# A change to a kernel

A Trainium2 kernel in raw Bass. Each change is traced through the code before it is run; then its result is given, and at the end why.

## The inputs

From the reference program:

~~~python
kernel_name = 'mk_decoder_postln_d2_seqx_r8_329c3f'
~~~

The reference program's inputs, by name, type and shape:

~~~text
x: float32 [32, 128, 128]
ctx_1024: float32 [32, 120, 128]
mask_1x1xSxS2_fk1: float32 [1, 1, 128, 120]
mask_Bx1xSxS2_ff0: float32 [32, 1, 128, 120]
L0_attn_Wq: float32 [128, 128]
L0_attn_Wk: float32 [128, 128]
L0_attn_Wv: float32 [128, 128]
L0_attn_Wc: float32 [128, 128]
L0_attn_terrace_mix: float32 [64]
L0_attn_index_decays: float32 [16, 64]
L0_attn_mega_decays: float32 [16]
L0_xattn_Wq: float32 [128, 128]
L0_xattn_bq: float32 [128]
L0_xattn_Wk: float32 [128, 128]
L0_xattn_bk: float32 [128]
L0_xattn_Wv: float32 [128, 128]
L0_xattn_bv: float32 [128]
L0_xattn_Wo: float32 [128, 128]
L0_xattn_bo: float32 [128]
L0_ffn_router_w: float32 [128, 8]
L0_ffn_w1: float32 [8, 128, 352]
L0_ffn_v1: float32 [8, 128, 352]
L0_ffn_w2: float32 [8, 352, 128]
L0_ffn_bias: float32 [128]
L1_attn_w_qkv: float32 [384, 128]
L1_attn_w_conv1: float32 [128]
L1_xattn_wq: float32 [128, 16, 8]
L1_xattn_wk: float32 [128, 16, 8]
L1_xattn_wv: float32 [128, 16, 8]
L1_xattn_wo: float32 [16, 8, 128]
L1_ffn_weight: float8_e4m3fn [128, 128]
L1_ffn_weight_scale: float32 []
L1_ffn_bias: float32 [128]
~~~

## The kernel

This version passes the check below. Parts that the changes do not touch are left out, as marked.

~~~python
from contextlib import ExitStack
import numpy as np
import concourse.bass as bass
from concourse import mybir
ALU = mybir.AluOpType
ACT = mybir.ActivationFunctionType
AX = mybir.AxisListType
F32 = mybir.dt.float32
F16 = mybir.dt.float16
I32 = mybir.dt.int32
U8 = mybir.dt.uint8
NSEQ, S, D, S2 = 32, 128, 128, 120
H, DH, SEG = 16, 8, 64
NB = 4
NG = NSEQ // NB
NJ, NQ = 4, 4
TERM = 32
NE, FF = 8, 352
CH = [(e, q, min(128, FF - 128 * q)) for e in range(NE) for q in range(3)]
# ... lines 20 to 24 left out
LAST = NG + 3
# ... lines 26 to 28 left out
assert len(_places) == len(CH)
# ... lines 30 to 35 left out
DEEP = 6
PBUF = 4
WQ, WK, WV, WO = range(4)
def reach(eng, sem, value):
    if isinstance(value, int) and value <= 0:
        return
    eng.wait_ge(sem, value)
def slot_at(i, p):
# ... lines 44 to 48 left out
    if not isinstance(i, int):
        return st, b, i - late, STEPS * i - 10 + p, (p + 2) % STEPS
    if not 0 <= i - late < NG:
        return None
    k = sum(0 <= t - l < NG for t in range(i + 1) for q, (_, _, l) in enumerate(POSITIONS) if t < i or q < p)
    return st, b, i - late, k, k % STEPS
def slot_before(i, p, count):
    while count:
# ... lines 57 to 59 left out
        count -= slot_at(i, p) is not None
    return slot_at(i, p)
def i_has_no_step(i, p):
    return isinstance(i, int) and STEPS * i + p < 0
def others_of(i):
    if not isinstance(i, int):
        return i - 1, i - 2, i - 3, i - 4
    return [i - late if 0 <= i - late < NG else None for late in (1, 2, 3, 4)]
def program(eng, step):
# ... lines 69 to 71 left out
    with eng.Fori(FIRST_FULL, NG) as i:
        for p in range(STEPS):
            step(i, p)
    for i in range(NG, LAST + 1):
        for p in range(STEPS if i < LAST else TAIL):
            step(i, p)
def decoder(nc, x_d, ctx_d, mask0_d, mask1_d, w_d, bias_d, terrace_d, decay_d, mega_d, rw_d, w1_d, v1_d,
            w2_d, conv_d, w8_d, wscale_d, ident_d, causal_d, block_d, lower_d, out_d):
    with ExitStack() as ctx:
# ... lines 81 to 90 left out
        pA, pB, pY = ps("pA"), ps("pB"), ps("pY")
        ident = sb("ident", [128, 128])
# ... lines 93 to 120 left out
        xc = sb("xc", [128, NB, 128])
# ... lines 122 to 136 left out
        P = sb("P", [128, PBUF, NJ, NQ, 128])
# ... lines 138 to 168 left out
        dacc = sb("dacc", [128, NB, 128])
        facc = sb("facc", [128, NB, 128])
# ... lines 171 to 174 left out
        dT = sb("dT", [128, NB, 128])
# ... lines 176 to 202 left out
        s_gate, s_val, s_gelu, s_h, s_y2, s_yw, s_acc = (sem(n) for n in (
            "s_gate", "s_val", "s_gelu", "s_h", "s_y2", "s_yw", "s_acc"))
        s_gst, s_gmv, s_gve, s_grs, s_gln = ({s: sem(f"s_{n}{s}") for s in "CDF"}
                                             for n in ("gst", "gmv", "gve", "grs", "gln"))
        s_dpe, s_ddve, s_dact = sem("s_dpe"), sem("s_ddve"), sem("s_dact")
# ... lines 208 to 216 left out
        DPE, DDVE, DACT = 11, 18, 4
        FDVE = 10
        @block.sync
        def _(sp):
            def load_x(n):
                reach(sp, s_ln["A"], NB * n)
                sp.dma_start(x0[:], x_d[bass.ds(n * NB, NB)].rearrange("b t d -> t b d")).then_inc(s_x, 16)
            def load_ctxB(n):
                reach(sp, s_ln["B"], NB * n)
                sp.dma_start(ctxB[0:S2], ctx_d[bass.ds(n * NB, NB)].rearrange("b t d -> t b d")).then_inc(s_ctxB, 16)
            def load_E(n, last):
                if last:
                    sp.wait_ge(s_xT, last[3] + 1)
                sp.dma_start(ctxE[0:S2], ctx_d[bass.ds(n * NB, NB)].rearrange("b t d -> t b d")).then_inc(s_ctxE, 16)
                if last:
                    sp.wait_ge(s_max, 4 * last[3] + 4)
                sp.dma_start(mask1[:], mask1_d[bass.ds(n * NB, NB)].rearrange("b o t m -> t (b o) m")).then_inc(s_mask1, 16)
            def store(n):
                sp.wait_ge(s_gln["F"], NB * n + NB)
# ... lines 236 to 238 left out
            for dst, src in (
                (ident[:], ident_d), (causal[:], causal_d), (mix[0:SEG, 0:1], terrace_d), (mix[SEG:128, 0:1], terrace_d),
# ... lines 241 to 261 left out
            with sp.Fori(FIRST_FULL, NG - 1) as i:
# ... lines 263 to 266 left out
            load_ctxB(NG - 1)
            for i in range(NG - 1, LAST + 1):
                store(i - 4)
                if i < NG + 2:
                    load_E(i - 2, slot_at(i, E_LAST))
            sp.wait_ge(s_out, 16 * NG)
        n_const = 16 * 14
        @block.tensor
        def _(pe):
            pe.wait_ge(s_const, n_const)
            pe.wait_ge(s_w, 32)
            pe.matmul(pY[:, 0:1], w[:, 12, :], conv[:], start=True, stop=True).then_inc(s_setup_pe, 1)
# ... lines 279 to 281 left out
            def front_xT(slot):
# ... lines 283 to 288 left out
                else:
                    pe.wait_ge(s_gln["D"], n * NB + (b + 1))
                    pe.wait_ge(s_ctxE, (n + 1) * 16)
                reach(pe, s_splitT_ev, k)
                last = pe.transpose(pM[:, 0:128], x_of[st][:, b, :], ident[:])
                if st != "A":
                    last = pe.transpose(pM[:, 128:256], (ctxB if st == "B" else ctxE)[:, b, :], ident[:])
                last.then_inc(s_xT, 1)
            def front_proj(slot):
# ... lines 298 to 301 left out
                if st == "A":
                    pe.matmul(pM[:, 0:384], xcT[:, 0, :], wr[:, 0:384], start=True, stop=True)
                    last = pe.matmul(pM[:, 384:448], w[:, base + WQ, :], xcT[:, 0, SEG:128], start=True, stop=True)
                else:
                    pe.matmul(pM[:, 0:128], xcT[:, 0, :], w[:, base + WQ, :], start=True, stop=True)
                    last = pe.matmul(pM[:, 128:384], xcT[:, 1, :], wr[:, (base + WK) * 128:(base + WO) * 128],
                                     start=True, stop=True)
                last.then_inc(s_proj, 1)
            def scores_split(slot):
# ... lines 311 to 315 left out
                for r in range(2):
                    for g in range(NQ):
                        c = (r * NQ + g) * 128
                        last = pe.transpose(m16[:, c:c + 128],
                                            split[:, u % 2, r, NQ * g:NQ * g + NQ].rearrange("p j t d -> p (j t d)"),
                                            ident16[:])
                last.then_inc(s_splitT, 1)
            def scores(slot, j):
# ... lines 324 to 326 left out
                reach(pe, s_max, 4 * k + (j - 1))
                r0 = TERM * j
                for g in range(NQ):
                    last = pe.matmul(pS[j % 2][:, 128 * g:128 * g + mw(st)], splitT[r0:r0 + 24, u % 2, 0, g, :],
                                     splitT[r0:r0 + 24, u % 2, 1, g, 0:mw(st)], start=True, stop=True)
                last.then_inc(s_score, 1)
            def probs_T(slot, j):
                st, b, n, k, u = slot
                pe.wait_ge(s_exp, 4 * k + (j + 1))
                reach(pe, s_PTl, 4 * k + j)
                for g in range(NQ):
                    last = pe.transpose(pT[0:mw(st), 128 * g:128 * g + 128], P[:, u % PBUF, j, g, 0:mw(st)], ident[:])
                last.then_inc(s_PT, 1)
            def values(slot):
# ... lines 341 to 343 left out
                reach(pe, s_res, k)
                for h in range(H):
# ... lines 346 to 349 left out
                    last = pe.matmul(o, lo, vh[0:mw(st), u % DEEP, h, :], start=False, stop=True)
                last.then_inc(s_pv, 1)
            def back_pcs(slot):
# ... lines 353 to 358 left out
                for h in range(H):
# ... lines 360 to 363 left out
                    last = pe.matmul(pO[:, h:h + 1], lo, carry_h[:, h:h + 1], start=False, stop=True)
                last.then_inc(s_pcs, 1)
            def back_kv(slot):
                st, b, n, k, u = slot
                if st != "A":
                    return
                pe.wait_ge(s_vp, 2 * (n * NB + (b + 1)))
                pe.matmul(pO[:, 0:128], qk32[0:SEG, u % DEEP, 1, :], vp[:], start=True, stop=True)
                pe.matmul(pO[SEG:128, 128:128 + H], ones[0:SEG, 0:SEG], pcs[:], start=True, stop=True).then_inc(s_kv, 1)
            def back_lin(slot):
                st, b, n, k, u = slot
                if st != "A":
                    return
                pe.wait_ge(s_kvm, 2 * (n * NB + (b + 1)))
                pe.matmul(pO[SEG:128, 0:128], qT32[:, u % DEEP, :], kvm[:], start=True, stop=True).then_inc(s_lin, 1)
            def back_yT(slot):
                st, b, n, k, u = slot
                pe.wait_ge(s_yo, k + 1)
                if st == "A":
                    pe.wait_ge(s_y, n * NB + (b + 1))
                pe.transpose(pO[:, 0:128], yo[:, u % 2, :], ident[:]).then_inc(s_yT, 1)
            def back_out(slot):
                st, b, n, k, u = slot
                pe.wait_ge(s_yT_ev, k + 1)
                pe.matmul(pO[:, 0:128], yT[:], w[:, wbase[st] + WO, :], start=True, stop=True).then_inc(s_proj_out, 1)
            def ffn_xT(n):
                pe.wait_ge(s_ln["B"], NB * (n + 1))
                reach(pe, s_fdve, FDVE * (n - 3) + 9)
                for b in range(NB):
                    last = pe.transpose(pA[:, 128 * b:128 * b + 128], xb[:, b, :], ident[:])
                last.then_inc(s_gT, 1)
            def ffn_router(n):
                pe.wait_ge(s_gT_ev, 2 * n + 1)
                if isinstance(n, int) and n == 0:
                    pe.wait_ge(s_ffn_w, 16 * 3)
                    pe.wait_ge(s_ffn_split, 8)
                for b in range(NB):
                    last = pe.matmul(pY[:, NE * b:NE * b + NE], gT32[:, b, :], rw[:], start=True, stop=True)
                last.then_inc(s_rt, 1)
            def ffn_out(n, c):
                e, q, m = CH[c]
                pe.wait_ge(s_h, n * len(CH) + (c + 1))
                if q == 0:
                    if e == 0:
                        pe.wait_ge(s_rt_dve, RTD * n + 1)
                    else:
                        pe.wait_ge(s_yw, NE * n + e)
                for b in range(NB):
                    last = pe.matmul(pY[:, 128 * b:128 * b + 128], Hh[0:m, c % 2, 128 * b:128 * b + 128],
                                     w2[0:m, e, q, :], start=(q == 0 and b == 0), stop=(q == 2),
                                     skip_group_check=True)
                last.then_inc(s_y2, 1)
            def ffn_chunk(n, c):
                e, q, m = CH[c]
                for bank, hi, lo, done, free in ((pA, w1h, w1l, s_gate, s_gelu), (pB, v1h, v1l, s_val, s_h)):
                    if c == 0:
                        pe.wait_ge(s_gT_ev, 2 * n + 2)
                        pe.wait_ge(s_gTl, n + 1)
                        if bank is pB:
                            reach(pe, s_ddve, DDVE * n)
                    else:
                        pe.wait_ge(free, n * len(CH) + c)
                    fs = slice(128 * q, 128 * q + m)
                    pe.matmul(bank[0:m, :], hi[:, e, fs], gTh[:], start=True, stop=False)
                    pe.matmul(bank[0:m, :], hi[:, e, fs], gTl[:], start=False, stop=False)
                    pe.matmul(bank[0:m, :], lo[:, e, fs], gTh[:], start=False, stop=True).then_inc(done, 1)
                if c >= 1:
                    ffn_out(n, c - 1)
            def agent(n, part):
                def each(out, lhs, rhs):
                    for b in range(NB):
                        last = pe.matmul(out(b), lhs(b), rhs(b), start=True, stop=True)
                    last.then_inc(s_dpe, 1)
                needs = {2: None, 3: 1, 4: 3, 5: 6, 6: 7, 7: 8, 8: 9, 9: 12, 10: 13, 11: 14}
                col = lambda b: pY[:, b:b + 1]
# ... lines 439 to 445 stand in the diff
                    pe.wait_ge(s_dact, DACT * n + 1)
                else:
                    pe.wait_ge(s_ddve, DDVE * n + needs[part])
                if part == 2:
                    each(col, lambda b: dT[:, b, :], lambda b: u_col[:])
                elif part == 3:
                    each(col, lambda b: xc[:, b, :], lambda b: dcol[:, 0, b:b + 1])
                elif part == 4:
                    pe.matmul(pY[0:NB, 0:128], dcol[:, 1, :], w[:, 13, :], start=True, stop=True).then_inc(s_dpe, 1)
                elif part == 5:
                    pe.matmul(pY[:, 0:NB], drow[:, 1, :], ident[0:NB, 0:NB], start=True, stop=True).then_inc(s_dpe, 1)
                elif part == 6:
                    pe.matmul(pY[:, 0:NB], w[:, 14, :], dcol[:, 2, :], start=True, stop=True).then_inc(s_dpe, 1)
                elif part == 7:
                    each(col, lambda b: dT[:, b, :], lambda b: dcol[:, 3, b:b + 1])
                elif part == 8:
                    pe.transpose(pY[0:NB, 0:128], dcol[:, 4, :], ident[:]).then_inc(s_dpe, 1)
                elif part == 9:
                    pe.matmul(pY[:, 0:NB], drow[:, 3, :], ident[0:NB, 0:NB], start=True, stop=True).then_inc(s_dpe, 1)
                elif part == 10:
                    each(col, lambda b: xc[:, b, :], lambda b: dcol[:, 5, b:b + 1])
                elif part == 11:
                    each(lambda b: pB[:, 128 * b:128 * b + 128],
# ... lines 469 to 474 stand in the diff
            def fp8_product(n):
                pe.wait_ge(s_fact, n + 1)
                for b in range(NB):
                    last = pe.matmul(pA[:, 128 * b:128 * b + 128], f16T[:, b, :], w8[:], start=True, stop=True)
                last.then_inc(s_fpe, 1)
            def between(i, p, place):
                nC, nD, _, nF = others_of(i)
                ending = nD if p <= 2 else nC
                at = (p, place)
                if nD is not None:
                    if at == (2, 0):
                        ffn_out(nD, len(CH) - 1)
                    if at in AGENT_PE:
# ... lines 488 to 496 stand in the diff
                        ffn_xT(nC)
                    if at == (5, 3):
                        ffn_router(nC)
                if ending is not None:
                    for c in CHUNKS_AT.get(at, ()):
                        ffn_chunk(ending, c)
            def step(i, p):
                f, g, v, b = (slot_at(i, p - lag) for lag in (0, 1, 3, 4))
                early = b and b[0] != "A"
                if g: scores_split(g)
                if v: probs_T(v, 0)
                if b: values(b)
                if f: front_xT(f)
                between(i, p, 0)
                if g:
                    scores(g, 0)
                    scores(g, 1)
# ... lines 514 to 531 stand in the diff
        def _(act):
            for dst, src in (
                (w[:, 4:16, :], w_d[4:16].rearrange("m p c -> p m c")), (conv[:], conv_d),
                (block_diag[:], block_d), (lower[:], lower_d), (rw[:], rw_d),
                (w8raw[:], w8_d), (wscale[:], wscale_d.partition_broadcast(128)),
            ):
                act.dma_start(dst, src).then_inc(s_w if dst.shape == w[:, 4:16, :].shape else s_const, 16)
            act.wait_ge(s_const, n_const)
            act.activation(mix[:, 1:2], mix[:, 0:1], ACT.Exp, scale=-1.0).then_inc(s_setup_act, 1)
            act.activation(decay[:], decay[:], ACT.Exp).then_inc(s_setup_act, 1)
            act.activation(mega[:], mega[:], ACT.Exp, scale=float(SEG)).then_inc(s_setup_act, 1)
            act.activation(ident16[:], ident[:], ACT.Copy).then_inc(s_setup_act, 1)
            def front_xT(slot):
                st, b, n, k, u = slot
                act.wait_ge(s_xT, k + 1)
                reach(act, s_proj, k)
                width = 1 if st == "A" else 2
                act.activation(xcT[:, 0:width, :], pM[:, 0:128 * width].rearrange("p (a c) -> p a c", a=width),
                               ACT.Copy).then_inc(s_xT_ev, 1)
            def front_proj(slot):
                st, b, n, k, u = slot
                if st == "B":
                    return
                act.wait_ge(s_proj, k + 1)
                reach(act, s_proj_out, k - DEEP + 1)
                act.activation(qk32[:, u % DEEP].rearrange("p a c -> p (a c)"), pM[:, 0:256], ACT.Copy)\
                    .then_inc(s_proj_ev, 1)
                act.activation(v32[:, u % DEEP, :], pM[:, 256:384], ACT.Copy).then_inc(s_proj_ev, 1)
                if st == "A":
                    act.activation(qT32[:, u % DEEP, :], pM[:, 384:448], ACT.Copy).then_inc(s_qT_ev, 1)
            def scores_split(slot):
                st, b, n, k, u = slot
                act.wait_ge(s_splitT, k + 1)
                reach(act, s_score, 4 * k - 4)
                act.activation(splitT[:, u % 2].rearrange("p r g c -> p (r g c)"), m16, ACT.Copy)\
                    .then_inc(s_splitT_ev, 1)
            def exp(slot, j):
                st, b, n, k, u = slot
                act.wait_ge(s_shift, 4 * k + (j + 1))
                t = P[:, u % PBUF, j, :, 0:mw(st)]
                act.activation(t, t, ACT.Exp).then_inc(s_exp, 1)
            def probs_hi(slot, j):
                st, b, n, k, u = slot
                act.wait_ge(s_PT, 4 * k + (j + 1))
                if j == 0:
                    reach(act, s_pv, k - 1)
                act.activation(PTh[0:mw(st), u % 2, j, :, :], pT[0:mw(st), :].rearrange("p (g l) -> p g l", g=NQ), ACT.Copy)\
                    .then_inc(s_PTh, 1)
            def carry_hi(slot):
                st, b, n, k, u = slot
                if st != "A":
                    return
                act.wait_ge(s_exp, 4 * k + 4)
                reach(act, s_pcs, n * NB + (b - 1))
                act.activation(pch[:, b % 2, 0:H, :], P[0:SEG, u % PBUF, :, :, 0:SEG].rearrange("p j g c -> p (j g) c"),
                               ACT.Copy).then_inc(s_pch, 1)
            def back_yT(slot):
                st, b, n, k, u = slot
                act.wait_ge(s_yT, k + 1)
                act.activation(yT[:], pO[:, 0:128], ACT.Copy).then_inc(s_yT_ev, 1)
            def ffn_xT(n):
                act.wait_ge(s_gT, n + 1)
                act.activation(gT32[:].rearrange("p b c -> p (b c)"), pA[:], ACT.Copy).then_inc(s_gT_ev, 1)
                act.activation(gTh[:], pA[:], ACT.Copy).then_inc(s_gT_ev, 1)
            def ffn_router(n):
                act.wait_ge(s_rt_dve, RTD * n + 3)
                act.activation(rt[:, 2], rt[:, 1], ACT.Exp).then_inc(s_rt_exp, 1)
            def ffn_chunk(n, c):
                e, q, m = CH[c]
                act.wait_ge(s_gate, n * len(CH) + (c + 1))
                if c >= 2:
                    act.wait_ge(s_h, n * len(CH) + (c - 1))
# ... lines 604 to 610 stand in the diff
            def agent_exp(n, dve_step, row, stat):
                act.wait_ge(s_ddve, DDVE * n + dve_step)
                act.activation(drow[:, row, :], pY[0:NB, 0:128], ACT.Exp, bias=dstat[:, stat:stat + 1],
                               accum_out=dstat[:, stat + 1:stat + 2]).then_inc(s_dact, 1)
            def fp8_xT(n):
                act.wait_ge(s_fpe, 2 * n + 1)
                act.activation(f16T[:].rearrange("p b c -> p (b c)"), pA[:], ACT.Copy).then_inc(s_fact, 1)
            def between(i, p, place):
                nC, nD, _, nF = others_of(i)
                ending = nD if p <= 2 else nC
                at = (p, place)
                if nD is not None:
                    for part in AGENT_PE.get(at, ()):
                        if part == 1: agent_xT(nD)
# ... lines 625 to 631 stand in the diff
                        ffn_xT(nC)
                    if at == (6, 1):
                        ffn_router(nC)
                if ending is not None:
                    for c in CHUNKS_AT.get(at, ()):
                        ffn_chunk(ending, c)
            def step(i, p):
                f, g, m, v, b = (slot_at(i, p - lag) for lag in (0, 1, 2, 3, 4))
                early = b and b[0] != "A"
                if g: scores_split(g)
                if v: probs_hi(v, 0)
                if f: front_xT(f)
                between(i, p, 0)
                if m: exp(m, 0)
                if early: back_yT(b)
                if v: probs_hi(v, 1)
                if m: exp(m, 1)
# ... lines 649 to 659 stand in the diff
            m16 = pM[:].bitcast(F16)
            program(act, step)
        @block.gpsimd
        def _(pool):
            for t in (ctxB, ctxE, split, vl, pch, pcl):
                pool.memset(t[:], 0.0)
            pool.memset(vh[:], 1.0)
            pool.memset(half[:], -0.5)
            pool.memset(ones[:], 1.0).then_inc(s_setup_pool, 1)
            pool.wait_ge(s_const, n_const)
            def carry_pool(c):
                pool.tensor_tensor(idle_pool[:, c:c + 1], half[:, 0:1], half[:, 0:1], ALU.add)
            def halves(out, in_):
                return pool.tensor_scalar(out, in_, 1.0, 1.0, ALU.mult, ALU.mult)
            def front_split(slot):
                st, b, n, k, u = slot
                pool.wait_ge(s_proj_ev, 2 * k + 2)
                reach(pool, s_splitT, k - 1)
                carry_pool(0)
                qk = qk32[:, u % DEEP].rearrange("p r (h d) -> p r h d", h=H)
                v = v32[:, u % DEEP].rearrange("p (h d) -> p h d", h=H)
                t = split[:, u % 2]
                halves(t[:, :, :, 0, :], qk)
                halves(t[:, 0, :, 1, :], qk[:, 0])
                halves(t[:, 1, :, 2, :], qk[:, 1]).then_inc(s_hi, 1)
                halves(vh[:, u % DEEP, :, 0:DH], v).then_inc(s_vhi, 1)
                pool.wait_ge(s_hi, k + 1)
                pool.tensor_tensor(t[:, 0, :, 2, :], qk[:, 0], t[:, 0, :, 0, :], ALU.subtract)
                pool.tensor_tensor(t[:, 1, :, 1, :], qk[:, 1], t[:, 1, :, 0, :], ALU.subtract).then_inc(s_split, 1)
                pool.wait_ge(s_vhi, k + 1)
                pool.tensor_tensor(vl[:, u % DEEP, :, 0:DH], v, vh[:, u % DEEP, :, 0:DH], ALU.subtract)\
                    .then_inc(s_vsplit, 1)
            def shift(slot, j):
                st, b, n, k, u = slot
                pool.wait_ge(s_max, 4 * k + (j + 1))
                t = P[:, u % PBUF, j, :, 0:mw(st)]
                pool.tensor_tensor(t, t, smax[:, u % PBUF, j, :].unsqueeze(2).to_broadcast([128, NQ, mw(st)]),
                                   ALU.subtract).then_inc(s_shift, 1)
            def carry_lo(slot):
                st, b, n, k, u = slot
# ... lines 700 to 714 left out
                t = ffn_buf[:].rearrange("p a b c -> p (a b c)")[:, 0:NE * FF]
                pool.wait_ge(s_wtmp, 16 * (a + 1))
                flat = lambda w: w[:].rearrange("p e f -> p (e f)")
                halves(flat(hi), t).then_inc(s_ffn_split, 2)
                pool.wait_ge(s_ffn_split, 4 * a + 2)
                pool.tensor_tensor(flat(lo), t, flat(hi), ALU.subtract).then_inc(s_ffn_split, 2)
            def ffn_start(n):
                pool.wait_ge(s_gT_ev, 2 * n + 2)
                pool.tensor_tensor(gTl[:], gT32[:].rearrange("p b c -> p (b c)"), gTh[:], ALU.subtract)\
                    .then_inc(s_gTl, 1)
            def ffn_acc(n):
                reach(pool, s_gln["C"], NB * n)
                pool.tensor_tensor(acc[:], xb[:], bias[:, 4, :].unsqueeze(1).to_broadcast([128, NB, 128]), ALU.add)\
                    .then_inc(s_acc, 1)
            def ffn_add(n, e):
                pool.wait_ge(s_acc, (NE + 1) * n + (e + 1))
                pool.wait_ge(s_yw, NE * n + (e + 1))
                pool.tensor_tensor(acc[:], acc[:], yw[:, e % 2], ALU.add).then_inc(s_acc, 1)
            def fp8_copy(n):
                pool.wait_ge(s_ln["E"], NB * (n + 1))
                reach(pool, s_fdve, FDVE * n)
                carry_pool(1)
                halves(xf[:].rearrange("p b c -> p (b c)"), xe[:].rearrange("p b c -> p (b c)")).then_inc(s_fcopy, 1)
            def fp8_scaled(n):
                pool.wait_ge(s_fdve, FDVE * n + 3)
                pool.tensor_tensor(fq[:, 0], xf[:], fsc[:, 2, :].unsqueeze(2).to_broadcast([128, NB, 128]), ALU.mult)\
                    .then_inc(s_fpool, 1)
            def fp8_round(n):
                pool.wait_ge(s_fdve, FDVE * n + 5)
                pool.tensor_tensor(fq[:, 0], fq[:, 0], fq[:, 1], ALU.add).then_inc(s_fpool, 1)
                pool.wait_ge(s_fpool, 3 * n + 2)
                pool.tensor_tensor(fq[:, 2], fq[:, 0], fq[:, 1], ALU.subtract).then_inc(s_fpool, 1)
            def between(i, p, place):
                nC, nD, nCopy, nF = others_of(i)
                ending = nD if p <= 2 else nC
                at = (p, place)
                if isinstance(i, int) and i == 0 and place == 0:
                    if p == 4: split_weights(w1h, w1l, 0)
                    if p == 9: split_weights(v1h, v1l, 1)
                if nD is not None:
# ... lines 755 to 761 stand in the diff
                if nF is not None:
                    if at == (0, 2):
                        fp8_scaled(nF)
                    if at == (1, 2):
                        fp8_round(nF)
                    if at == (4, 2):
                        group_rstd("F", nF)
                if nC is not None:
                    if at == (5, 2):
                        ffn_start(nC)
                    if at == (6, 1):
                        ffn_acc(nC)
                if ending is not None:
                    for c in CHUNKS_AT.get(at, ()):
                        if c > 0 and c % 3 == 0:
                            ffn_add(ending, c // 3 - 1)
            def step(i, p):
                f, g, v, b = (slot_at(i, p - lag) for lag in (0, 1, 3, 4))
                between(i, p, 0)
                if g:
                    shift(g, 0)
                    shift(g, 1)
                between(i, p, 1)
                if f: front_split(f)
                between(i, p, 2)
                if g:
                    shift(g, 2)
                    shift(g, 3)
                if b: back_rstd(b)
                between(i, p, 3)
                if v: carry_lo(v)
            program(pool, step)
        @block.vector
        def _(dve):
            def carry_dve(c):
                dve.memset(idle[:, c:c + 1], 0.0)
            done_setup = [0]
            def step(ins):
                done_setup[0] += 1
# ... lines 801 to 828 left out
            step(dve.tensor_copy(u_col[:], pY[:, 0:1]))
            def front_proj(slot):
# ... lines 831 to 834 left out
                reach(dve, s_proj_out, k - DEEP + 1)
# ... lines 836 to 838 left out
            def scores(slot, j, old=None):
# ... lines 840 to 842 left out
                if j == 0:
                    reach(dve, s_PTl, 4 * (k - PBUF + 1))
# ... lines 845 to 850 left out
                for g in range(NQ):
                    last = dve.tensor_tensor_reduce(P[:, u % PBUF, j, g, 0:m], pS[j % 2][:, 128 * g:128 * g + m], mask,
                                                    1.0, -3e38, ALU.add, ALU.max, smax[:, u % PBUF, j, g:g + 1])
                last.then_inc(s_max, 1)
            def probs_lo(slot, j):
                st, b, n, k, u = slot
                dve.wait_ge(s_PTh, 4 * k + (j + 1))
                if j == 0:
                    reach(dve, s_pv, k - 1)
# ... lines 860 to 863 left out
            def back_y(slot):
# ... lines 865 to 876 left out
                last = dve.tensor_tensor(yo[:, i, :].rearrange("p (h d) -> p h d", h=H), oview()[:, :, 0:DH],
                                         rz[:, i, :].unsqueeze(2).to_broadcast([128, H, DH]), ALU.mult)
                last.then_inc(s_yo, 1)
# ... lines 880 to 891 left out
            def back_kvm(slot):
                st, b, n, k, u = slot
                if st != "A":
                    return
                dve.wait_ge(s_kv, n * NB + (b + 1))
                dve.tensor_scalar(rsum[SEG:128, :], pO[SEG:128, 128:128 + H], EPS, None, ALU.add)\
                    .then_inc(s_kvm, 1)
                dve.tensor_tensor(kvm[:], pO[:, 0:128], block_diag[:], ALU.mult).then_inc(s_kvm, 1)
                na = n * NB + b
                dve.wait_ge(s_kvm, 2 * na + 1)
                dve.reciprocal(rsum[SEG:128, :], rsum[SEG:128, :]).then_inc(s_lin_ev, 1)
                dve.wait_ge(s_lin_ev, 3 * na + 1)
                dve.tensor_scalar(rsum[SEG:128, :], rsum[SEG:128, :], mix[SEG:128, 3:4], None, ALU.mult)\
                    .then_inc(s_lin_ev, 1)
            def back_ylin(slot):
                st, b, n, k, u = slot
                if st != "A":
                    return
                na = n * NB + b
                dve.wait_ge(s_lin_ev, 3 * na + 2)
                dve.wait_ge(s_lin, na + 1)
                dve.tensor_tensor(ylin[SEG:128, :].rearrange("p (h d) -> p h d", h=H),
                                  pO[SEG:128, 0:128].rearrange("p (h d) -> p h d", h=H),
                                  rsum[SEG:128, :].unsqueeze(2).to_broadcast([SEG, H, DH]), ALU.mult)\
                    .then_inc(s_lin_ev, 1)
                dve.wait_ge(s_lin_ev, 3 * na + 3)
                dve.tensor_tensor(yo[SEG:128, u % 2, :], yo[SEG:128, u % 2, :], ylin[SEG:128, :], ALU.add)\
                    .then_inc(s_y, 1)
            def back_res(slot):
                st, b, n, k, u = slot
                i = u % 2
                dve.wait_ge(s_proj_out, k + 1)
                dve.tensor_tensor(res[:, i, :], pO[:, 0:128], x_of[st][:, b, :], ALU.add).then_inc(s_res, 1)
                dve.wait_ge(s_res, k + 1)
                if st == "B":
                    dve.tensor_tensor(res[:, i, :], res[:, i, :], bias[:, 3, :], ALU.add).then_inc(s_resb, 1)
                    dve.wait_ge(s_resb, n * NB + (b + 1))
                dve.bn_stats(st6[:, i, :], res[:, i, :]).then_inc(s_st, 1)
                dve.wait_ge(s_st, k + 1)
                carry_dve(2)
                dve.bn_aggr(mv[:, i, :], st6[:, i, :]).then_inc(s_mv, 1)
                dve.wait_ge(s_mv, k + 1)
                dve.tensor_scalar(ve[:, i:i + 1], mv[:, i, 1:2], EPS, None, ALU.add).then_inc(s_ve, 1)
            def last_norm(slot):
# ... lines 936 to 938 left out
                if st == "E":
                    reach(dve, s_fcopy, n)
                if st == "B":
                    reach(dve, s_acc, (NE + 1) * (n - 1) + 1)
                    reach(dve, s_gT, n)
                dve.tensor_scalar(dst_of[st][:, b, :], res[:, i, :], mv[:, i, 0:1], rstd[:, i:i + 1],
                                  ALU.subtract, ALU.mult).then_inc(s_ln[st], 1)
            def group_stats(s, n, src):
                for b in range(NB):
                    dve.bn_stats(gst[s][:, b, :], src[:, b, :]).then_inc(s_gst[s], 1)
                dve.wait_ge(s_gst[s], NB * n + NB)
                carry_dve(3)
                for b in range(NB):
                    dve.bn_aggr(gmv[s][:, b, :], gst[s][:, b, :]).then_inc(s_gmv[s], 1)
                dve.wait_ge(s_gmv[s], NB * n + NB)
                dve.tensor_scalar(gve[s][:], gmv[s][:, :, 1], EPS, None, ALU.add).then_inc(s_gve[s], 1)
# ... lines 955 to 962 left out
            def router_logits(n):
                dve.wait_ge(s_rt, n + 1)
                router_step(n, 1, dve.tensor_copy(rt[:, 0].rearrange("p b e -> p (b e)"), pY[:, 0:NB * NE]))
# ... lines 966 to 980 left out
            def router_gates(n):
                above = lower[:, NE * NE:].unsqueeze(1).to_broadcast([128, NB, NE])
                dve.tensor_reduce(rt[:, 4], rt64[:, 1], AX.X, ALU.add)
                router_step(n, 9, dve.tensor_reduce(rt[:, 5], rt64[:, 1].rearrange("p b a c -> p b c a"), AX.X, ALU.add))
                router_step(n, 10, dve.tensor_tensor(rt[:, 6], rt[:, 4], rt[:, 5], ALU.subtract))
                router_step(n, 11, dve.tensor_tensor(rt[:, 6], rt[:, 6], above, ALU.add))
                router_step(n, 12, dve.scalar_tensor_tensor(out=rt[:, 7], in0=rt[:, 6], scalar=1.5, in1=rt[:, 3],
                                                            op0=ALU.is_lt, op1=ALU.mult))
            def ffn_weigh(n, e):
                dve.wait_ge(s_y2, n * len(CH) + 3 * (e + 1))
                if e >= 2:
                    dve.wait_ge(s_acc, (NE + 1) * n + e)
                dve.tensor_tensor(yw[:, e % 2], pY[:].rearrange("p (b c) -> p b c", b=NB),
                                  rt[:, 7, :, e].unsqueeze(2).to_broadcast([128, NB, 128]), ALU.mult)\
                    .then_inc(s_yw, 1)
            def ffn_chunk(n, c):
                e, q, m = CH[c]
                dve.wait_ge(s_gelu, n * len(CH) + (c + 1))
                dve.wait_ge(s_val, n * len(CH) + (c + 1))
                if c >= 2:
                    dve.wait_ge(s_y2, n * len(CH) + (c - 1))
                dve.tensor_tensor(Hh[0:m, c % 2, :], pB[0:m, :], G[0:m, c % 2, :], ALU.mult).then_inc(s_h, 1)
                if q == 0 and e >= 1:
                    ffn_weigh(n, e - 1)
            def agent(n, part):
                def step(number, ins):
                    ins.then_inc(s_ddve, 1)
                    dve.wait_ge(s_ddve, DDVE * n + number)
                def product(i):
                    dve.wait_ge(s_dpe, DPE * n + i)
                def exped(i):
                    dve.wait_ge(s_dact, DACT * n + i)
                if part == 2:
                    product(2)
                    step(1, dve.tensor_scalar(dcol[:, 0, :], pY[:, 0:NB], float(D) ** -0.5, None, ALU.mult))
                    step(2, dve.tensor_tensor(dcol[:, 7, :], dcol[:, 0, :], dcol[:, 0, :], ALU.subtract))
                elif part == 3:
                    product(3)
                    step(3, dve.tensor_copy(dcol[:, 1, :], pY[:, 0:NB]))
                elif part == 4:
                    product(4)
                    step(4, dve.tensor_reduce(dstat[:, 0:1], pY[0:NB, 0:128], AX.X, ALU.max, negate=True))
                elif part == "softmax c":
                    exped(3)
                    step(5, dve.reciprocal(dstat[:, 1:2], dstat[:, 1:2]))
                    step(6, dve.tensor_scalar(drow[:, 1, :], drow[:, 0, :], dstat[:, 1:2], None, ALU.mult))
                elif part in (5, 6, 7):
                    product(part)
                    step(part + 2, dve.tensor_copy(dcol[:, part - 3, :], pY[:, 0:NB]))
                elif part == 8:
                    product(8)
                    step(10, dve.tensor_reduce(dstat[:, 2:3], pY[0:NB, 0:128], AX.X, ALU.max, negate=True))
                elif part == "softmax n":
                    exped(4)
                    step(11, dve.reciprocal(dstat[:, 3:4], dstat[:, 3:4]))
                    step(12, dve.tensor_scalar(drow[:, 3, :], drow[:, 2, :], dstat[:, 3:4], None, ALU.mult))
                elif part in (9, 10):
                    product(part)
                    step(part + 4, dve.tensor_copy(dcol[:, part - 4, :], pY[:, 0:NB]))
                elif part == 11:
                    product(11)
                    for b in range(NB):
# ... lines 1043 to 1050 stand in the diff
            def fp8_scale(n):
                dve.wait_ge(s_fcopy, n + 1)
                fp8_step(n, 1, dve.tensor_reduce(fsc[:, 0, :], xf[:], AX.X, ALU.max, apply_absolute_value=True))
                fp8_step(n, 2, dve.tensor_scalar(fsc[:, 1, :], fsc[:, 0, :], 1e-12, 1.0 / 448.0, ALU.max, ALU.mult))
                dve.tensor_scalar(fsc[:, 3, :], fsc[:, 1, :], wscale[:, 0:1], None, ALU.mult)
                fp8_step(n, 3, dve.reciprocal(fsc[:, 2, :], fsc[:, 1, :]))
            def fp8_units(n):
                dve.wait_ge(s_fpool, 3 * n + 1)
                fp8_step(n, 4, dve.tensor_scalar(fq[:, 1].bitcast(I32), fq[:, 0].bitcast(I32), 0x7F800000, None,
                                                 ALU.bitwise_and))
                fp8_step(n, 5, dve.tensor_scalar(fq[:, 1], fq[:, 1], 2.0 ** -6, 1.5 * 2.0 ** 20, ALU.max, ALU.mult))
            def fp8_finish(n):
                dve.wait_ge(s_fpe, 2 * n + 2)
                for b in range(NB):
                    dve.scalar_tensor_tensor(out=facc[:, b, :], in0=pA[:, 128 * b:128 * b + 128],
                                             scalar=fsc[:, 3, b:b + 1], in1=bias[:, 5, :], op0=ALU.mult,
# ... lines 1067 to 1073 stand in the diff
                at = (p, place)
                if nD is not None:
                    if at == (2, 0):
                        ffn_weigh(nD, NE - 1)
                        dve.wait_ge(s_acc, (NE + 1) * (nD + 1))
                        group_stats("C", nD, acc)
                    if at == (2, 1):
# ... lines 1081 to 1111 stand in the diff
                if v: probs_lo(v, 0)
                if b: back_y(b)
                between(i, p, 0)
# ... lines 1115 to 1133 stand in the diff
def kernel(**inputs):
    import concourse.bacc as bacc
    from concourse.bass_utils import run_bass_kernel_spmd
    a = {k: np.ascontiguousarray(v) for k, v in inputs.items()}
    flat = lambda t: t.reshape(128, 128)
    l1 = a["L1_attn_w_qkv"]
    mats = [a["L0_attn_Wq"].T, a["L0_attn_Wk"].T, a["L0_attn_Wv"].T, a["L0_attn_Wc"].T,
            a["L0_xattn_Wq"], a["L0_xattn_Wk"], a["L0_xattn_Wv"], a["L0_xattn_Wo"],
            flat(a["L1_xattn_wq"]), flat(a["L1_xattn_wk"]), flat(a["L1_xattn_wv"]), flat(a["L1_xattn_wo"]),
            l1[0:128], l1[128:256].T, l1[256:384], l1[256:384].T]
    arrays = {
        "x": a["x"], "ctx": a["ctx_1024"], "mask0": a["mask_1x1xSxS2_fk1"], "mask1": a["mask_Bx1xSxS2_ff0"],
        "w": np.stack(mats),
        "bias": np.concatenate([a["L0_xattn_bq"], a["L0_xattn_bk"], a["L0_xattn_bv"], a["L0_xattn_bo"],
                                a["L0_ffn_bias"], a["L1_ffn_bias"]]),
        "terrace": a["L0_attn_terrace_mix"].reshape(SEG, 1),
        "decay": a["L0_attn_index_decays"].T, "mega": a["L0_attn_mega_decays"],
        "rw": a["L0_ffn_router_w"], "w1": a["L0_ffn_w1"], "v1": a["L0_ffn_v1"], "w2": a["L0_ffn_w2"],
        "conv": a["L1_attn_w_conv1"].reshape(128, 1),
        "w8": a["L1_ffn_weight"].view(np.uint8).T, "wscale": a["L1_ffn_weight_scale"].reshape(1),
        "ident": np.eye(128, dtype=np.float32),
        "causal": np.where(np.tril(np.ones((128, 128), bool)), 0.0, -1e30).astype(np.float32),
        "block": (np.kron(np.eye(H), np.ones((DH, DH))) * np.sqrt(DH)).astype(np.float32),
        "lower": np.tile(np.concatenate([np.tril(np.ones((NE, NE)), -1).ravel(), NE - 1.0 - np.arange(NE)]), (128, 1))
        .astype(np.float32),
    }
    nc = bacc.Bacc("TRN2", target_bir_lowering=False, num_devices=1)
    feeds, args = {}, []
    for name, t in arrays.items():
        t = np.ascontiguousarray(t)
        feeds[f"in_{name}"] = t
        args.append(nc.dram_tensor(f"in_{name}", t.shape, mybir.dt.from_np(t.dtype), kind="ExternalInput").ap())
    args.append(nc.dram_tensor("out_0", (NSEQ, S, D), F32, kind="ExternalOutput").ap())
    decoder(nc, *args)
    r = run_bass_kernel_spmd(nc, [feeds], core_ids=[0])
    return r.results[0]["out_0"]
~~~

## The check

Each version is built for the chip and then run in the instruction-level simulator with its race detector on. The run must end, and the outputs must be finite and agree with the reference within bounds. A version can fail by a data race, a semaphore race, a deadlock, NaN or inf, wrong values, a read of memory that it has not written, or a refusal by the build. The simulator fills memory that was never written with NaN and refuses most reads of bytes that still belong to an earlier tile.

## Change 1, to the kernel above

~~~diff
--- before.py
+++ after.py
@@ -439,7 +439,7 @@
                 if part == 1:
                     pe.wait_ge(s_gln["C"], NB * (n + 1))
                     for b in range(NB):
-                        last = pe.transpose(pA[:, 128 * b:128 * b + 128], xc[:, b, :], ident[:])
+                        last = pe.transpose(pY[:, 128 * b:128 * b + 128], xc[:, b, :], ident[:])
                     last.then_inc(s_dpe, 1)
                     return
                 if part == 2:
@@ -469,6 +469,7 @@
                          lambda b: dcol[:, 6, b:b + 1].to_broadcast([128, 128]), lambda b: w[:, 15, :])
             def fp8_xT(n):
                 pe.wait_ge(s_fpool, 3 * n + 3)
+                reach(pe, s_gelu, len(CH) * (n + 3))
                 for b in range(NB):
                     last = pe.transpose(pA[:, 128 * b:128 * b + 128], fq[:, 2, b, :], ident[:])
                 last.then_inc(s_fpe, 1)
@@ -488,9 +489,9 @@
                         for part in AGENT_PE[at]:
                             agent(nD, part)
                 if nF is not None:
-                    if at == (3, 2):
+                    if at == (2, 0):
                         fp8_xT(nF)
-                    if at == (3, 3):
+                    if at == (2, 1):
                         fp8_product(nF)
                 if nC is not None:
                     if at == (5, 1):
@@ -514,18 +515,18 @@
                 if b: back_pcs(b)
                 if early: back_yT(b)
                 if v: probs_T(v, 1)
+                if b: back_kv(b)
                 between(i, p, 1)
-                if b: back_kv(b)
+                if b: back_lin(b)
                 if early: back_out(b)
                 if f: front_proj(f)
                 if v: probs_T(v, 2)
-                if b: back_lin(b)
+                if b and not early: back_yT(b)
                 if g: scores(g, 2)
                 between(i, p, 2)
-                if b and not early: back_yT(b)
+                if b and not early: back_out(b)
                 if g: scores(g, 3)
                 if v: probs_T(v, 3)
-                if b and not early: back_out(b)
                 between(i, p, 3)
             program(pe, step)
         @block.scalar
@@ -604,7 +605,7 @@
                 act.activation(G[0:m, c % 2, :], pA[0:m, :], ACT.Gelu).then_inc(s_gelu, 1)
             def agent_xT(n):
                 act.wait_ge(s_dpe, DPE * n + 1)
-                act.activation(dT[:].rearrange("p b c -> p (b c)"), pA[:], ACT.Copy).then_inc(s_dact, 1)
+                act.activation(dT[:].rearrange("p b c -> p (b c)"), pY[:], ACT.Copy).then_inc(s_dact, 1)
             def agent_token(n):
                 act.wait_ge(s_ddve, DDVE * n + 2)
                 act.activation(dcol[:, 7, :], dcol[:, 7, :], ACT.Exp).then_inc(s_dact, 1)
@@ -625,7 +626,7 @@
                         if part == 2: agent_token(nD)
                         if part == 4: agent_exp(nD, 4, 0, 0)
                         if part == 8: agent_exp(nD, 10, 2, 2)
-                if nF is not None and at == (3, 2):
+                if nF is not None and at == (2, 0):
                     fp8_xT(nF)
                 if nC is not None:
                     if at == (5, 1):
@@ -649,11 +650,11 @@
                 between(i, p, 1)
                 if f: front_proj(f)
                 if v: probs_hi(v, 2)
+                if b and not early: back_yT(b)
                 if m:
                     exp(m, 2)
                     exp(m, 3)
                 between(i, p, 2)
-                if b and not early: back_yT(b)
                 if v: probs_hi(v, 3)
                 between(i, p, 3)
                 if v: carry_hi(v)
@@ -755,7 +756,7 @@
                     if at == (2, 0):
                         ffn_add(nD, NE - 1)
                         group_rstd("C", nD)
-                    if at == (5, 3):
+                    if at == (6, 0):
                         group_rstd("D", nD)
                 if nCopy is not None and at == (11, 0):
                     fp8_copy(nCopy)
@@ -1043,8 +1044,6 @@
                         dve.scalar_tensor_tensor(out=dacc[:, b, :], in0=pB[:, 128 * b:128 * b + 128],
                                                  scalar=dcol[:, 7, b:b + 1], in1=xc[:, b, :], op0=ALU.mult,
                                                  op1=ALU.add).then_inc(s_ddve, 1)
-                    dve.wait_ge(s_ddve, DDVE * (n + 1))
-                    group_stats("D", n, dacc)
             def fp8_step(n, number, ins):
                 ins.then_inc(s_fdve, 1)
                 dve.wait_ge(s_fdve, FDVE * n + number)
@@ -1067,7 +1066,6 @@
                                              op1=ALU.add).then_inc(s_fdve, 1)
                 dve.wait_ge(s_fdve, FDVE * n + 9)
                 fp8_step(n, 10, dve.tensor_tensor(facc[:], facc[:], xf[:], ALU.add))
-                group_stats("F", n, facc)
             def between(i, p, place):
                 nC, nD, _, nF = others_of(i)
                 ending = nD if p <= 2 else nC
@@ -1081,31 +1079,36 @@
                         group_norm("C", nD, acc, xc)
                     for part in AGENT_DVE.get(at, ()):
                         agent(nD, part)
-                    if at == (6, 0):
+                    if at == (5, 3):
+                        dve.wait_ge(s_ddve, DDVE * (nD + 1))
+                        group_stats("D", nD, dacc)
+                    if at == (6, 1):
                         group_norm("D", nD, dacc, xd, (0, 1))
-                    if at == (10, 0):
+                    if at == (10, 1):
                         group_norm("D", nD, dacc, xd, (2, 3))
                 if nF is not None:
                     if at == (0, 1):
                         fp8_scale(nF)
                     if at == (1, 1):
                         fp8_units(nF)
+                    if at == (3, 1):
+                        fp8_finish(nF)
                     if at == (4, 1):
-                        fp8_finish(nF)
+                        group_stats("F", nF, facc)
                     if at == (4, 3):
                         reach(dve, s_out, 16 * nF)
                         group_norm("F", nF, facc, yout)
                 if nC is not None:
                     if at == (6, 0):
                         router_logits(nC)
+                    if at == (7, 0):
+                        router_gates(nC)
                 if ending is not None:
                     for c in CHUNKS_AT.get(at, ()):
                         ffn_chunk(ending, c)
                 if nC is not None:
-                    if at == (6, 2):
+                    if at == (6, 3):
                         router_probs(nC)
-                    if at == (6, 3):
-                        router_gates(nC)
             def step(i, p):
                 f, g, v, b, c = (slot_at(i, p - lag) for lag in (0, 1, 3, 4, 5))
                 early = b and b[0] != "A"
@@ -1115,19 +1118,19 @@
                 if g: scores(g, 0, slot_before(i, p - 1, PBUF))
                 if b: back_vp(b)
                 if v: probs_lo(v, 1)
+                if b: back_kvm(b)
                 if g: scores(g, 1)
                 if c: last_norm(c)
                 between(i, p, 1)
-                if b: back_kvm(b)
+                if b: back_ylin(b)
                 if early: back_res(b)
                 if f: front_proj(f)
-                if b: back_ylin(b)
                 if v: probs_lo(v, 2)
                 if g: scores(g, 2)
                 between(i, p, 2)
+                if b and not early: back_res(b)
                 if v: probs_lo(v, 3)
                 if g: scores(g, 3)
-                if b and not early: back_res(b)
                 between(i, p, 3)
             dve.wait_ge(s_setup_pool, 1)
             program(dve, step)
~~~

### Trace

1. Hunks in diff order.
 - PE `agent` part 1: transposes go to `pY` instead of `pA`.
 - PE `fp8_xT`: new line `reach(pe, s_gelu, len(CH) * (n + 3))` before the `pA` transposes.
 - PE `between`: `fp8_xT` moves (3,2)→(2,0), `fp8_product` (3,3)→(2,1).
 - PE `step`: `back_kv`, `back_lin`, late `back_yT` and late `back_out` each move earlier (bank `pO`).
 - ACT: `agent_xT` reads `pY`; `fp8_xT` moves to (2,0); late `back_yT` moves before `exp(m, 2)`.
 - Pool: `group_rstd("D")` moves (5,3)→(6,0).
 - DVE: the D and F `group_stats` become separate calls at (5,3) and (4,1). `fp8_finish` moves to (3,1), D norms to (6,1) and (10,1), `router_gates` to (7,0), `router_probs` to (6,3). `back_kvm`, `back_ylin` and late `back_res` move earlier.

2. Constants: `NG = NSEQ // NB` = 32 // 4 = 8. `LAST = NG + 3` = 11. `CH` has 8 × 3 = 24 entries. `others_of(i)` gives nC = i-1, nD = i-2, nCopy = i-3, nF = i-4, each None outside 0..7 when `i` is a Python int.

3. `agent` part 1 in `pY`. Could the transposes overwrite a live FFN result? The last reader of `pY` for that group is `ffn_weigh(nD, 7)`, which increments `s_yw`. Pool's `ffn_add` waits for that and raises `s_acc`, on which DVE waits before `group_stats("C")` and `group_norm("C")`. PE waits `s_gln["C"]` at `NB * (n + 1)`, so the read is over. Four 128-column fp32 blocks fill 2 KiB, one bank. After it, part 2 overwrites `pY` only after `pe.wait_ge(s_dact, DACT * n + 1)`, which ACT's `agent_xT` increments after its read. This move is ordered on both sides.

4. `fp8_xT` on `pA`, earlier than before. Its new wait guards against ACT's Gelu still reading `pA`. At iteration i, nF = i-4, so n+3 = i-1, and the value is 24·(i-1): every Gelu of groups 0..i-2, the last being nD. The chunks of nD finish before (2,0), since `ffn_out(nD, len(CH) - 1)` stands there.
 - First trip, i=4, n=0: value 72, the Gelus of groups 0, 1, 2. nD = 2, so all are already issued on ACT before its own (2,0). Met.
 - Middle, i=7, n=3: value 144, groups 0..5, nD = 5. Met.
 - i=9, n=5: value 192, groups 0..7, nD = 7. Met, exactly the last Gelu.

5. The tail: does that value stay reachable after the FFN groups run out? The tail loop is `for i in range(NG, LAST + 1)`, i = 8, 9, 10, 11. At i=10, nD = 8 is outside 0..7 and becomes None, while nF = 6 is valid. PE therefore enters `fp8_xT(6)` at (2,0) and waits `s_gelu >= 24 * 9 = 216`. At i=11, n=7 would ask for 240.

6. Who raises `s_gelu`? The printed increment is `act.activation(G[0:m, c % 2, :], pA[0:m, :], ACT.Gelu).then_inc(s_gelu, 1)`, one per chunk. `ffn_chunk` is called only under `if ending is not None`, with ending one of nD or nC, that is for groups 0..7: 8 × 24 = 192. The waits `dve.wait_ge(s_gelu, n * len(CH) + (c + 1))` and PE's `pe.wait_ge(free, n * len(CH) + c)` count on the same absolute scale, so no extra increment can be hidden without breaking them. The maximum is 192.

7. Does `reach` excuse the large value? Its body returns early only for an int `value <= 0`; otherwise it runs `eng.wait_ge(sem, value)`. 216 is positive, so PE waits for 216 with the semaphore at 192 for ever. ACT's `fp8_xT(6)` then waits on `s_fpe` at 13, DVE's `fp8_finish(6)` on `s_fpe` at 14, and SP's `store(6)` on `s_gln["F"]`. Nothing downstream can release PE. The Trainium skill's page on debugging hangs names an unsatisfiable semaphore wait as a usual cause of a kernel hang.

8. Could a race come earlier? `pA` after `fp8_product`: `ffn_xT(nC)` at (5,1) waits `FDVE * (n - 3) + 9`, where n-3 is nF. `fp8_finish` itself waits for `FDVE * n + 9` after its four `pA` reads, so that threshold covers them. `fp8_product` waits `s_fact`, after ACT's copy of `pA`. Ordered.

9. `pO` moves. Before `between(i, p, 1)`, PE `back_kv` waits `s_vp` from `back_vp`, which DVE issues first; DVE `back_kvm` then waits `s_kv`. `back_lin` waits both `s_kvm` increments, `back_ylin` waits `s_lin`. Late `back_yT` waits `s_y`, raised after `back_ylin` has read `pO`. ACT's copy waits `s_yT`, `back_out` waits `s_yT_ev`, `back_res` waits `s_proj_out`. Is there a cycle with `probs_hi(v, 2)` ahead of ACT's `back_yT`? PE issues `probs_T(v, 2)` before late `back_yT`, so the chain advances.

10. The statistics. D: DVE waits `DDVE * (nD + 1)` before `group_stats("D")`, replacing the removed wait. F: `fp8_step(n, 10, ...)` waits for its own result before the later `group_stats`. Pool's D `group_rstd` at (6,0) follows DVE's (5,3), and DVE's norm at (6,1) follows both. `router_gates` at (7,0) precedes the chunks of its own place; whether an earlier chunk already needs `rt[:, 7]` depends on `CHUNKS_AT`, which is left out. No fault is shown here.

11. Weighing: the only proven fault is the unreachable wait at i=10, certain on every schedule because 216 exceeds the total of 192. The moves met earlier close on printed waits, apart from the left-out lines. The forecast is that iterations through i=9 run, then PE stops for ever at `fp8_xT(6)` and the run ends as a deadlock.

Verdict before the run: it deadlocks (chance of passing: 3 in 100).

### Result

The version deadlocked.

~~~text
DeadlockException: Deadlock detected!
simulate(): machine quiescent with 34 timeline(s) still parked — deadlock:
  core 0 I-10448: parked on SemWait { wait: SyncWait { sync_type: semaphore, id: 168, ant_name: Some("s_gelu"), wait_mode: sem_ge_imm, wait_value: Some(216), wait_reg: None }, receive_overhead_ns: 29 }
  core 0 I-13108: parked on SemWait { wait: SyncWait { sync_type: semaphore, id: 193, ant_name: Some("s_fpe"), wait_mode: sem_ge_imm, wait_value: Some(13), wait_reg: None }, receive_overhead_ns: 8 }
  core 0 I-14997: parked on SemWait { wait: SyncWait { sync_type: semaphore, id: 117, ant_name: Some("s_proj_ev"), wait_mode: sem_ge_imm, wait_value: Some(190), wait_reg: None }, receive_overhead_ns: 8 }
[cut]
~~~

## Trying a fix

Steps 5 to 7 already found this: the first line's wait on `s_gelu` for 216 is 24 * 9 at n = 6, above the 192 increments of eight groups. `s_fpe` 13 is ACT's 2 * 6 + 1 behind it. The count must stop at `NG` groups.

~~~diff
--- before.py
+++ after.py
@@ -470,5 +470,5 @@
             def fp8_xT(n):
                 pe.wait_ge(s_fpool, 3 * n + 3)
-                reach(pe, s_gelu, len(CH) * (n + 3))
+                reach(pe, s_gelu, len(CH) * (min(n + 3, NG) if isinstance(n, int) else n + 3))
                 for b in range(NB):
                     last = pe.transpose(pA[:, 128 * b:128 * b + 128], fq[:, 2, b, :], ident[:])
~~~

For n = 5, 6 and 7 the wait is now for 192, which the last Gelu reaches; smaller n keeps its guard. The loop variable stays below `NG`, so its value is at most 144 and needs no cap. The remaining risk is a fault hidden in the last two iterations, or in the moved `router_gates`, whose place against the left-out `CHUNKS_AT` is unproven. The other printed orders close, so a pass is likely. Chance of passing: 86 in 100.

The patched version passed the check.

The patched version passed, so the capped count can be met in the tail; it was not run on a chip. The patch cures the fault and gives up no part of the change. The pass covers the moved hunks only together, so it proves none alone. Dropping the wait would, by the printed code, be another repair, which was not run: at (2,0) `ffn_out(nD, len(CH) - 1)` already waits `s_h`, which DVE raises after its `s_gelu` wait. At i=10 and i=11 that call is absent, but PE passed it for group 7, the last group, at i=9.

## Why change 1 failed

The rule, from the code, is that a wait for at least a count must not exceed the total of its semaphore's increments, since `reach` drops only an int `value <= 0`.

Before the change, PE's `fp8_xT` had no wait on `s_gelu`. In `agent` part 1, `pe.wait_ge(s_gln["C"], NB * (n + 1))` followed every Gelu of nD through `s_acc`, `s_yw`, `s_y2` and `s_h`; that part 1 stood before `fp8_xT` rests on the left-out `AGENT_PE`, but the `ffn_out` at (2,0) stood before it in any case. At i=10 and i=11 no later Gelu exists, and `s_fpool` follows DVE's earlier reads of `pA` through `s_fdve`.

A chip would be harmed too: the Trainium skill's page on debugging hangs gives unsatisfiable semaphore waits as a kernel-level cause of hangs.

The trace in hindsight. The forecast was right. Steps 5 to 7 decided it and hold. Step 4's claim that the chunks of nD are issued before (2,0) follows from the printed `ffn_out(nD, len(CH) - 1)` there, whose wait on `s_h` needs the last chunk. Step 10's open point on `rt[:, 7]` rests on the left-out `CHUNKS_AT`. The patched version passed with one line mended, so in the simulator the moved `pO`, `pY` and statistics blocks and the moved `router_gates` raised no complaint.

To carry over. When a wait is added whose count runs ahead of its own group, such as `n + 3`, evaluate it for the last groups of the tail against the total number of increments the semaphore ever gets.
